# A change to a kernel

A Trainium2 kernel in raw Bass. Each change is traced through the code before it is run; then its result is given, and at the end why.

## The inputs

From the reference program:

~~~python
kernel_name = 'mk_macaron_d1_jaxref_r8_2dbc9f'
~~~

The reference program's inputs, by name, type and shape:

~~~text
L0_attn_q: float32 [2, 512, 512]
L0_attn_w_qkv: float32 [6144, 512]
L0_attn_w_dense: float32 [512, 4096]
L0_ffn_gate_w: float32 [16, 512]
L0_ffn_w_gate_up: float32 [16, 256, 512]
L0_ffn_w_down: float32 [16, 512, 128]
L0_ffn_shared_w_gate_up: float32 [1024, 512]
L0_ffn_shared_w_down: float32 [512, 512]
~~~

## The kernel

This version passes the check below. Parts that the changes do not touch are left out, as marked.

~~~python
from contextlib import ExitStack
from collections import namedtuple
import concourse.bass as bass
from concourse import mybir
F32 = mybir.dt.float32
F32R = mybir.dt.float32r
U32 = mybir.dt.uint32
I32 = mybir.dt.int32
ALU = mybir.AluOpType
ACT = mybir.ActivationFunctionType
AX_X = mybir.AxisListType.X
P = 128
BATCH, SEQ, HID = 2, 512, 512
TOK = BATCH * SEQ
TT = TOK // P
HC = HID // P
NEXP, INTER = 16, 128
NSH = 4
HALF = TT // BATCH
SLOTS = NSH * BATCH
BEFORE = 4
TILES = (2 * TOK + NEXP * (P - 1)) // P
# ... lines 23 to 28 left out
EARLY = (1, 8)
# ... lines 30 to 33 left out
KV, G, D = 8, 4, 128
ST = SEQ // P
SCORE_SCALE = float(D) ** -0.5
MASKED = -1.0e30
EPS = 1e-5
# ... lines 39 to 44 stand in the diff
        def sb(name, shape, dt, stack=keep):
            return stack.enter_context(nc.sbuf_tensor(name, shape, dt))
        def pair(name, shape, stack=keep):
            return [sb(f"{name}_hi", shape, F32R, stack), sb(f"{name}_lo", shape, F32R, stack)]
        def sem(name):
            return keep.enter_context(nc.semaphore(name))
        def sems(prefix, names):
            return namedtuple("Sems", names)(*[sem(f"{prefix}_{n}") for n in names.split()])
        bank = [keep.enter_context(nc.psum_tensor(f"bank{i}", [P, 512], F32)) for i in range(8)]
# ... lines 54 to 56 left out
        gw_raw = sb("gw_raw", [P, HC, NEXP], F32)
        gw = sb("gw", [P, HC, 2, NEXP], F32R)
# ... lines 59 to 69 left out
        earlier = sb("earlier", [P, NEXP, NEXP], F32)
# ... lines 71 to 73 left out
        rows = sb("rows", [P, TT, 2], U32)
# ... lines 75 to 84 left out
                scores = sb("logits", [P, TT, NEXP], F32, sub)
# ... lines 86 to 92 left out
                chosen = sb("chosen", [P, TT, NEXP], F32R, sub)
# ... lines 94 to 114 left out
        with ExitStack() as st:
            raw_q = sb("raw_q", [P, G, HC, D], F32, st)
            raw_kv = sb("raw_kv", [P, 2, HC, D], F32, st)
# ... lines 118 to 135 stand in the diff
            q_first = sb("q_first", [P, P], F32, st)
            k_first = [sb(f"k_first{b}", [P, P], F32, st) for b in range(2)]
            v_last = [sb(f"v_last{b}", [P, D], F32, st) for b in range(2)]
            pT_last = sb("pT_last", [P, P], F32, st)
# ... lines 140 to 145 stand in the diff
        consts = sems("consts", "mem ident below earlier counts fold ranks zero causal0 causal")
        NORMS = 3
# ... lines 148 to 155 stand in the diff
               for n in range(2)]
        tile_part = sems("tile_part", "front_hi front_lo front_mm back_hi back_lo x_lo")
        gathered = [sem(f"gathered{t}") for t in range(TT)]
# ... lines 159 to 165 stand in the diff
                return
            eng.wait_ge(s, value)
        ones_f = experts[:, (NEXP - 1) * FW + HID:(NEXP - 1) * FW + HID + P]
        below_f = experts[:, (NEXP - 1) * FW + HID + P:(NEXP - 1) * FW + HID + 2 * P]
        block = keep.enter_context(nc.Block())
# ... lines 171 to 191 left out
        def exists(s, first, last):
            return first <= s <= last if isinstance(s, int) else True
        def att_slots(eng, slot):
# ... lines 195 to 199 left out
            for k in range(8 + 1):
                slot(KV - 1, k)
# ... lines 202 to 210 stand in the diff
            return r if isinstance(u, int) and u >= UNITS - G else among[r]
        XPOS = (None, 2, 4, 6)
        def first_cuts(cut, first=0, last=2 + G):
            flat = "p c d -> p (c d)"
            for n, (w, raw) in enumerate([(wks, raw_kv[:, 0]), (wvs, raw_kv[:, 1])]
                                         + [(wqs[r], raw_q[:, r]) for r in range(G)]):
                if first <= n < last:
# ... lines 218 to 228 stand in the diff
                    cut(wvs[0][:].rearrange(flat), wvs[1][:].rearrange(flat), raw_kv[:, 1].rearrange(flat), base + 2)
# ... lines 230 to 236 stand in the diff
            def load_x(pair_at):
                s = (loaded.x0, loaded.x1, loaded.x2, loaded.x3)[pair_at]
                part = slice(2 * pair_at, 2 * pair_at + 2)
                sp.dma_start(x[:, part, :], xv[:, part, :]).then_inc(s, 16)
# ... lines 241 to 254 left out
            def feed_forward(n):
# ... lines 256 to 261 left out
                if n == 0:
                    load_x(2)
                    load_x(3)
# ... lines 265 to 276 stand in the diff
                    if n == 0 and e == 4:
                        load_shared(n, 2)
                    load_expert(e)
                if n == 1:
# ... lines 281 to 287 stand in the diff
                for k in range(4):
                    load_tile(n, 0, k)
                left = range(NEXP // 2 + EARLY[n], NEXP)
# ... lines 291 to 311 left out
                for k in range(TILES % 4):
                    if k == TILES % 4 - 2:
                        sp.wait_ge(moe[n].gu_mm, TILES)
# ... lines 315 to 317 left out
            sp.wait_ge(moe[0].y_mm, TILES)
            sp.dma_start(raw_kv[:], wkv[0]).then_inc(loaded.kv, 16)
# ... lines 320 to 331 stand in the diff
                sp.wait_ge(ffn[1].added, HALF * BEFORE + t + 1)
                sp.dma_start(out[t * P:(t + 1) * P, :], x[:, t, :]).then_inc(stored, 16)
            sp.wait_ge(stored, TT * 16)
        @block.gpsimd
        def _(pool):
# ... lines 337 to 364 left out
            def routed(n):
# ... lines 366 to 379 left out
                at, _ = places(pool, 0)
# ... lines 381 to 383 left out
            def feed_forward(n):
                if n == 1:
# ... lines 386 to 392 stand in the diff
                            out=x_rows, out_offset=bass.IndirectOffsetOnAxis(ap=rows[:, t, m:m + 1], axis=0),
                            in_=xn[:, t, :], in_offset=None).then_inc(route[n].scattered, 16)
# ... lines 395 to 407 left out
            def slot(g, k):
                u = 8 * g + k
                r = k % 4
                if exists(u, 0, UNITS - 1):
                    for i in (3, 2, 0, 1):
                        if i == 3:
                            wait(pool, att.inv, u + 1)
# ... lines 415 to 421 stand in the diff
            feed_forward(0)
# ... lines 423 to 426 left out
            nc.gpsimd.affine_select(out=causal[:, 384:512], in_=causal[:, 384:512], compare_op=ALU.is_ge, fill=MASKED,
                                    base=0, pattern=[[-1, P]], channel_multiplier=1).then_inc(consts.causal, 1)
# ... lines 429 to 431 left out
        def _(act):
            def roots(n, h):
                act.wait_ge(norm[n].var, h + 1)
                part = slice(HALF * h, HALF * h + HALF)
                nc.scalar.activation(root[:, part], rvar[:, part], ACT.Sqrt).then_inc(norm[n].root, 1)
            def turned_norm(n, h):
                for t in range(HALF * h, HALF * h + HALF):
                    act.wait_ge(norm[n].transposed, t + 1)
                    nc.scalar.activation(xnT[0][:, :, t * P:(t + 1) * P],
                                         bank[norm_bank(n, t)][:].rearrange("p (c t) -> p c t", c=HC),
                                         ACT.Copy).then_inc(norm[n].hi, 1)
# ... lines 443 to 526 left out
            def attention():
                def high_parts(g, k):
# ... lines 529 to 531 left out
                        act.wait_ge(att.proj_mm, PROJ_AHEAD + 7 * (2 * g) + XPOS[2] + 1)
# ... lines 533 to 542 stand in the diff
                        wait(act, att.pv_mm, u)
                    if n == 2:
                        nc.scalar.activation(pT_last[:], bank[b][:, hi_col - lo_col:hi_col - lo_col + P], ACT.Copy)
                    nc.scalar.activation(pT[0][:, lo_col:hi_col], bank[b][:, 0:hi_col - lo_col],
                                         ACT.Copy).then_inc(att.t_hi, 1)
# ... lines 548 to 557 left out
                def slot(g, k):
# ... lines 559 to 566 left out
                    if exists(u, 0, UNITS - 1):
                        for n, i in enumerate((3, 2, 0, 1)):
                            act.wait_ge(att.masked, 4 * u + n + 1)
# ... lines 570 to 575 stand in the diff
                        act.wait_ge(att.proj_mm, PROJ_AHEAD + 2)
                        key(1)
                    elif exists(u, 0, UNITS - 2):
                        turns = XPOS[1] if isinstance(u, int) and u == 1 else qpos(u, r)
# ... lines 580 to 589 stand in the diff
                            key(1 - b)
# ... lines 591 to 598 left out
                nc.scalar.activation(vT[:], bank[3][:], ACT.Copy).then_inc(att.v_first, 1)
                act.wait_ge(att.proj_mm, 3)
                query(bank[1])
                roots(1, 1)
                act.wait_ge(att.proj_mm, PROJ_AHEAD + 1)
# ... lines 604 to 620 stand in the diff
                shared(n, 0, 1)
# ... lines 622 to 647 left out
        def _(dve):
            def statistics(n, h):
                s = norm[n]
                part = slice(HALF * h, HALF * h + HALF)
                count = [(2 * HALF + 5) * (n * BATCH + h)]
                def then(ins):
                    count[0] += 1
                    ins.then_inc(norm_chain, 1)
                    dve.wait_ge(norm_chain, count[0])
# ... lines 657 to 663 stand in the diff
                    nc.vector.bn_stats(stats[:, t, :], x[:, t, :]).then_inc(norm_chain, 1)
                    count[0] += 1
                for t in range(HALF * h, HALF * h + HALF):
                    dve.wait_ge(norm_chain, count[0] - HALF + 1 + t % HALF)
                    nc.vector.bn_aggr(mv[:, t, :], stats[:, t, :]).then_inc(norm_chain, 1)
                count[0] += HALF
                dve.wait_ge(norm_chain, count[0])
                then(nc.vector.tensor_scalar(veps[:, part], mv[:, part, 1], EPS, None, ALU.add))
                nc.vector.reciprocal(rvar[:, part], veps[:, part]).then_inc(s.var, 1)
                return then
            def scaled(n, h, then):
                s = norm[n]
                part = slice(HALF * h, HALF * h + HALF)
                dve.wait_ge(s.root, h + 1)
                then(nc.vector.tensor_tensor(newt[:, part], root[:, part], root[:, part], ALU.mult))
                then(nc.vector.tensor_tensor(newt[:, part], newt[:, part], veps[:, part], ALU.mult))
                then(nc.vector.tensor_scalar(newt[:, part], newt[:, part], -0.5, 1.5, ALU.mult, ALU.add))
                then(nc.vector.tensor_tensor(rstd[:, part], newt[:, part], root[:, part], ALU.mult))
                for t in range(HALF * h, HALF * h + HALF):
                    nc.vector.tensor_scalar(xn[:, t, :], x[:, t, :], mv[:, t, 0:1], rstd[:, t:t + 1], ALU.subtract,
                                            ALU.mult).then_inc(s.mul, 1)
            def normalise(n, h):
                scaled(n, h, statistics(n, h))
            def turned_norm(n, h):
                s = norm[n]
                for t in range(HALF * h, HALF * h + HALF):
                    dve.wait_ge(s.hi, t + 1)
                    nc.vector.tensor_tensor(xnT[1][:, :, t * P:(t + 1) * P],
                                            bank[norm_bank(n, t)][:].rearrange("p (c t) -> p c t", c=HC),
                                            xnT[0][:, :, t * P:(t + 1) * P].bitcast(F32),
                                            ALU.subtract).then_inc(s.lo, 1)
# ... lines 695 to 778 left out
            def low(n, s):
                f = ffn[n]
                dve.wait_ge(f.act_hi, s + 1)
                nc.vector.tensor_tensor(ab_of(s)[1][:], sg[s % 2][:], ab_of(s)[0][:].bitcast(F32),
                                        ALU.subtract).then_inc(f.act_lo, 1)
# ... lines 784 to 831 left out
            def combine(n, t):
                for m in range(2):
                    for tile in (t, t + 1):
# ... lines 835 to 838 left out
                        nc.vector.scalar_tensor_tensor(out=x[:, tile, :], in0=yg[:, tile, m, :],
                                                       scalar=wtop[:, tile, m:m + 1], in1=x[:, tile, :],
                                                       op0=ALU.mult, op1=ALU.add).then_inc(moe[n].added, 1)
            def attention():
                def turned_lo(u, n, lo_col, hi_col, b):
                    dve.wait_ge(att.t_hi, 3 * u + n + 1)
                    nc.vector.tensor_tensor(pT[1][:, lo_col:hi_col], bank[b][:, 0:hi_col - lo_col],
# ... lines 846 to 851 stand in the diff
                    if exists(u, 0, UNITS - 1):
                        for n, (i, bk, c) in enumerate(((3, 3, 0), (2, 4, 0), (0, 4, 384), (1, 5, 0))):
# ... lines 854 to 856 left out
                            w = P * (i + 1)
# ... lines 858 to 866 stand in the diff
                    if exists(u, 1, UNITS):
                        turned_lo(u - 1, 2, COL[2], COL[3], 6)
                    if isinstance(u, int) and u == 0:
# ... lines 870 to 872 left out
                        low(kT[1][1][:], bank[0][:], kT[1][0][:], att.proj_out)
                    elif exists(u, 0, UNITS - 2):
# ... lines 875 to 888 stand in the diff
                            low(kT[1 - b][1][:], bank[0][:], kT[1 - b][0][:], att.proj_out)
                        if r == 2:
                            dve.wait_ge(att.proj_mm, PROJ_AHEAD + 7 * quad + XPOS[2] + 1)
# ... lines 892 to 904 left out
                nc.vector.tensor_tensor(vv[0][1][:, 0:3, :].rearrange("p c d -> p (c d)"), bank[0][:, 0:3 * P],
                                        vv[0][0][:, 0:3, :].bitcast(F32).rearrange("p c d -> p (c d)"),
# ... lines 907 to 916 stand in the diff
                    turned_norm(2 * n, 0)
# ... lines 918 to 926 stand in the diff
# ... lines 927 to 960 left out
        def _(pe):
            def turn_norm(n, h):
                if n == 0:
                    pe.wait_ge(consts.ident, 1)
                for t in range(HALF * h, HALF * h + HALF):
                    pe.wait_ge(norm[n].mul, t + 1)
                    if n != 1:
                        wait(pe, norm[n].lo, t - 3)
                    for c in range(HC):
                        last = nc.tensor.transpose(bank[norm_bank(n, t)][:, c * P:(c + 1) * P], xn[:, t, c * P:(c + 1) * P],
                                                   ident[:])
# ... lines 972 to 978 stand in the diff
                    for c in range(HC):
                        nc.tensor.matmul(bank[1 + 2 * b][0:2 * NEXP, :], gw[:, c].rearrange("p a e -> p (a e)"),
# ... lines 981 to 993 left out
            def first_gate_up(n):
                f = ffn[n]
                for m, (a, b) in enumerate(PARTS):
                    if m == 0:
                        pe.wait_ge(f.gu_hi, 1)
                        pe.wait_ge(norm[2 * n].hi, HALF)
                    elif m == 1:
                        pe.wait_ge(norm[2 * n].lo, HALF)
                    else:
# ... lines 1003 to 1009 stand in the diff
                        if m == 2:
                            last.then_inc(done, 1)
# ... lines 1012 to 1111 left out
            def attention():
# ... lines 1113 to 1126 left out
                def turn(par, j, b, at):
                    for i in range(j, ST):
# ... lines 1129 to 1151 stand in the diff
                    before = PROJ_AHEAD + 7 * quad
                    if exists(u, 0, UNITS - 1):
                        if isinstance(u, int) and u == 0:
                            pe.wait_ge(att.v_first, 1)
# ... lines 1156 to 1160 left out
                        for n, (bk, tiles) in enumerate(((3, ((3, 0),)), (4, ((2, 0), (0, 384))), (5, ((1, 0),)))):
# ... lines 1162 to 1164 left out
                            for i, c in tiles:
# ... lines 1166 to 1169 left out
                                for m, (a, z) in enumerate(PARTS):
# ... lines 1171 to 1202 stand in the diff
                            if j == ST - 1:
# ... lines 1204 to 1206 left out
                            for m, (a, z) in enumerate(PARTS):
                                last = nc.tensor.matmul(bank[1][:, j * P:SEQ], vv[bu][a][:, j, :],
                                                        pT[z][:, COL[j]:COL[j] + SEQ - j * P],
                                                        start=(j == 0 and m == 0), stop=False,
                                                        skip_group_check=True)
                        last.then_inc(att.pv_mm, 1)
                    if r and exists(u, 2, UNITS - 5):
# ... lines 1214 to 1220 stand in the diff
                        if r == 3:
                            turn_value(at)
                pe.wait_ge(norm[1].lo, HALF)
                pe.wait_ge(att.w_lo, 1)
# ... lines 1225 to 1227 left out
                pe.wait_ge(att.w_lo, 3)
                project(wqs[0], 0, 0, bank[1])
                pe.wait_ge(att.w_lo, 4)
                project(wqs[1], 0, 0, bank[2])
                pe.wait_ge(att.v_first, 1)
# ... lines 1233 to 1241 stand in the diff
            def feed_forward(n):
# ... lines 1243 to 1288 left out
    return dict(x=q.reshape(TOK, HID), ffn_w=ffn_w, gate_w=gate_w, wq=wq, wkv=wkv, wd=wd)
# ... lines 1290 to 1305 left out
~~~

## The check

Each version is built for the chip and then run in the instruction-level simulator with its race detector on. The run must end, and the outputs must be finite and agree with the reference within bounds. A version can fail by a data race, a semaphore race, a deadlock, NaN or inf, wrong values, a read of memory that it has not written, or a refusal by the build. The simulator fills memory that was never written with NaN and refuses most reads of bytes that still belong to an earlier tile.

## Change 1, to the kernel above

~~~diff
--- before.py
+++ after.py
@@ -39,6 +39,17 @@
 TRI = [P * i * (i + 1) // 2 for i in range(ST + 1)]
 COL = [0, 512, 896, 1152]
 PARTS = ((0, 0), (0, 1), (1, 0))
+PRODUCTS = ("a11", "s2", "s3", "a22", "a12", "s1", "s4")
+WEIGHT = {"a11": "b11", "s2": "t2", "s3": "t3", "a22": "t4", "a12": "b21", "s1": "t1", "s4": "b22"}
+BLOCK = {"a11": (0, 0), "s2": (0, 1), "s3": (1, 1), "a22": (1, 0), "a12": (0, 0), "s1": (1, 1), "s4": (0, 1)}
+FRESH = ("a11", "a12", "s1")
+NP = len(PRODUCTS)
+LEFT = ("a11", "a12", "a22", "s3", "s1", "s2", "s4")
+RIGHT = ("b11", "t3", "t1", "t2", "t4", "b21", "b22")
+SUMS = ("s3", "s1", "s2", "s4")
+DONE = (-8, -7, -5, -3, -1, 0, 2, 4)
+LAST = ("a11", "a12", "s2", "s1", "s3", "s4", "a22")
+LAST_BANK = {"a11": 3, "s2": 3, "s3": 3, "a22": 3, "a12": 1, "s1": 2, "s4": 2}
 def build(nc, x_in, ffn_w, gate_w, wq, wkv, wd, out):
     keep = ExitStack()
     with keep:
@@ -118,18 +129,30 @@
             raw_d = sb("raw_d", [P, G, HID], F32, st)
             with ExitStack() as sub:
                 yg = sb("yg", [P, TT, 2, HID], F32, sub)
-            oT = [[None] * G, [pair(f"oT1_{r}", [P, SEQ], st) for r in range(G)]]
-            pT = pair("pT", [P, TRI[ST]], st)
+            left1 = {i: pair(f"left1_{i}", [P, 2 * P], st) for i in PRODUCTS}
+            first_o = sb("first_o", [P, SEQ], F32, st)
+            pT = pair("pT", [P, COL[ST - 1]], st)
+            o_diff = sb("o_diff", [P, 2 * P], F32, st)
             sp_ = [sb(f"scores{p}", [P, TRI[ST]], F32, st) for p in range(2)]
             wqs = [pair(f"wqs{r}", [P, HC, D], st) for r in range(G)]
             wks = pair("wks", [P, HC, D], st)
             wvs = pair("wvs", [P, HC, D], st)
-            wds = [pair(f"wds{r}", [P, HID], st) for r in range(G)]
+            right = {i: pair(f"right_{i}", [P, 2, HID // 2], st) for i in ("b11", "t2", "t3", "t1")}
             kT = [pair("kT0", [P, SEQ], st), None]
             qT = pair("qT", [P, SEQ], st)
             kT[1] = pair("kT1", [P, SEQ], st)
-            oT[0][G - 1] = pair(f"oT0_{G - 1}", [P, SEQ], st)
-            oT[0][:G - 1] = [pair(f"oT0_{r}", [P, SEQ], st) for r in range(G - 1)]
+            left0 = [{}, {}]
+            def left_block(i, parities):
+                block = pair(f"left0_{i}_{len(parities)}{parities[0]}", [P, 2 * P], st)
+                for b in parities:
+                    left0[b][i] = block
+            for i in ("a22", "s3"):
+                left_block(i, (0, 1))
+            for i in ("a12", "s1", "s4"):
+                left_block(i, (0,))
+            for i in ("a11", "s2"):
+                left_block(i, (0, 1))
+            left_block("a12", (1,))
             vT = sb("vT", [P, SEQ], F32, st)
             vv = [pair(f"vv{b}", [P, ST, D], st) for b in range(2)]
             causal = sb("causal", [P, 512], F32, st)
@@ -140,6 +163,12 @@
             nmax = [sb(f"nmax{p}", [P, ST], F32, st) for p in range(2)]
             psumr = [sb(f"psumr{p}", [P, ST], F32, st) for p in range(2)]
             pinv = [sb(f"pinv{p}", [P, ST], F32, st) for p in range(2)]
+            for i in ("t4", "b21", "b22"):
+                right[i] = pair(f"right_{i}", [P, 2, HID // 2], st)
+            for i in ("s1", "s4"):
+                left_block(i, (1,))
+            raw_b = {f"b{j + 1}{c + 1}": raw_d[:, j::2, c * (HID // 2):(c + 1) * (HID // 2)] for j in range(2) for c in range(2)}
+            raw_b |= dict(t1=raw_b["b11"], t3=raw_b["b12"], t2=raw_b["b11"], t4=raw_b["b11"])
         x_rows = nc.dram_tensor("x_rows", [TILES * P, HID], F32).ap()
         y_rows = nc.dram_tensor("y_rows", [TILES * P, HID], F32).ap()
         loaded = sems("loaded", "x0 x1 x2 x3 gate q kv d")
@@ -148,8 +177,9 @@
         norm = [sems(f"norm{n}", "var root mul transposed hi lo") for n in range(NORMS)]
         norm_chain = sem("norm_chain")
         raw_loaded = [sem(f"raw_loaded{p}") for p in range(2)]
-        route = [sems(f"route{n}", "gate_hi gate_lo logits out turned sub exp chain chosen ranked table rows cleared scattered")
+        route = [sems(f"route{n}", "logits out turned sub exp chain chosen ranked table rows scattered")
                  for n in range(2)]
+        once = sems("once", "gate_hi gate_lo cleared")
         ffn = [sems(f"ffn{n}", "gu_hi gu_lo dn_hi dn_lo g_mm u_mm silu mul act_hi act_lo d_mm added")
                for n in range(2)]
         moe = [sems(f"moe{n}", "weights x_mm x_out gu_mm silu mul h_mm h_out y_mm y_out added")
@@ -159,7 +189,7 @@
         tile_in = [sem(f"tile_in{k}") for k in range(RING)]
         tile_out = [sem(f"tile_out{k}") for k in range(RING)]
         att = sems("att", "w_hi w_lo proj_mm proj_hi proj_out s_mm masked exp inv normed t_mm t_hi t_lo "
-                          "pv_mm pv_hi pv_lo o_mm added v_first")
+                          "pv_mm o_mm added v_first left_hi left_lo left_sum right_hi right_lo right_sum")
         stored = sem("stored")
         def wait(eng, s, value):
             if isinstance(value, int) and value <= 0:
@@ -202,9 +232,38 @@
         def att_tail(slot, first, last):
             for k in range(8 + first, 8 + last + 1):
                 slot(KV - 1, k)
-        def o_bank(u):
-            return bank[(0, 1, 2, 3)[u - UNITS - 1] if isinstance(u, int) and u > UNITS else 2]
         UNITS = KV * BATCH * G
+        def products(g, k):
+            u = 8 * g + k
+            if isinstance(u, int) and u > UNITS:
+                done = NP * (2 * KV - 1)
+                if u == UNITS + 1:
+                    return [(i, done + LAST.index(i), bank[LAST_BANK[i]]) for i in LAST]
+                return []
+            if not exists(u, 5, UNITS):
+                return []
+            first = 2 * ((k - 5) % 4)
+            done = 2 * NP * (g + k // 8) + DONE[k % 8]
+            return [(i, done + n, bank[0 if isinstance(u, int) and u >= UNITS - 1 and i in ("s1", "s4") else 2])
+                    for n, i in enumerate(PRODUCTS[first:first + 2])]
+        def quad_of(g, k):
+            return 2 * g + (k - 5) // 4
+        def left(i, head_pair, b):
+            return left1[i] if head_pair else left0[b][i]
+        def last_read(i, g, k, head_pair):
+            quad = 2 * g + (k - 1) // 4
+            b = (k - 1) // 4 % 2
+            back = 1 if head_pair or left0[0][i] is left0[1][i] else 2
+            return NP * (quad - back) + PRODUCTS.index(i) + 1
+        def evacuated(g, k):
+            quad, r = 2 * g + k // 4, k % 4
+            if r == 0:
+                return att.left_lo, 2 * NP * (quad - 1) + NP + 1
+            if r == 1:
+                return att.left_sum, 2 * len(SUMS) * quad
+            if r == 2:
+                return att.left_lo, 2 * NP * quad + 1
+            return att.left_sum, 2 * len(SUMS) * quad + len(SUMS)
         PROJ_AHEAD = 4
         QPOS = (0, 1, 3, 5)
         def qpos(u, r, among=QPOS):
@@ -218,11 +277,7 @@
                     cut(w[0][:].rearrange(flat), w[1][:].rearrange(flat), raw.rearrange(flat), n + 1)
         def cuts(g, k, cut):
             flat = "p c d -> p (c d)"
-            base = 6 + 10 * g
-            if k == 4:
-                for r in range(G):
-                    n = base + 3 + r if exists(8 * g + k, 0, UNITS - 9) else base + 1 + r
-                    cut(wds[r][0][:], wds[r][1][:], raw_d[:, r], n)
+            base = 6 + 6 * g
             if exists(8 * g + k, 0, UNITS - 9):
                 if k == 3:
                     cut(wks[0][:].rearrange(flat), wks[1][:].rearrange(flat), raw_kv[:, 0].rearrange(flat), base + 1)
@@ -230,7 +285,7 @@
                 if 4 <= k <= 7:
                     r = k - 4
                     cut(wqs[r][0][:].rearrange(flat), wqs[r][1][:].rearrange(flat), raw_q[:, r].rearrange(flat),
-                        base + 7 + r)
+                        base + 3 + r)
         @block.sync
         def _(sp):
             xv = x_in.rearrange("(t p) h -> p t h", p=P)
@@ -265,12 +320,12 @@
                     sp.dma_start(gw_raw[:], gate_w).then_inc(loaded.gate, 16)
                 load_shared(n, 1)
                 if n == 1:
-                    sp.wait_ge(att.o_mm, UNITS)
+                    sp.wait_ge(att.o_mm, 2 * KV * NP)
                 if n == 0:
                     sp.wait_ge(consts.zero, 1)
                     sp.dma_start(x_rows.rearrange("(j p) h -> p j h", p=P),
                                  experts[:, (NEXP - 1) * FW:(NEXP - 1) * FW + HID].unsqueeze(1).to_broadcast([P, TILES, HID])
-                                 ).then_inc(route[n].cleared, 16)
+                                 ).then_inc(once.cleared, 16)
                 def load_expert(e):
                     sp.dma_start(experts[:, e * FW:(e + 1) * FW], ffn_w[e]).then_inc(moe[n].weights, 16)
                 for e in range(NEXP // 2):
@@ -281,7 +336,7 @@
                     load_shared(n, 2)
                 sp.wait_ge(moe[n].weights, LOADED_HALF)
                 if n == 0:
-                    sp.wait_ge(route[n].cleared, 16)
+                    sp.wait_ge(once.cleared, 16)
                 for e in range(NEXP // 2, NEXP // 2 + EARLY[n]):
                     load_expert(e)
                 sp.wait_ge(route[n].scattered, 2 * TT * 16)
@@ -320,12 +375,12 @@
             sp.dma_start(raw_q[:], wq[0]).then_inc(loaded.q, 16)
             sp.dma_start(raw_d[:], wd[0]).then_inc(loaded.d, 16)
             with sp.Fori(1, KV) as g:
-                wait(sp, att.w_hi, 6 + 10 * (g - 1))
-                wait(sp, att.w_lo, 6 + 10 * (g - 1))
+                wait(sp, att.w_hi, 6 + 6 * (g - 1))
+                wait(sp, att.w_lo, 6 + 6 * (g - 1))
                 sp.dma_start(raw_kv[:], wkv[bass.ds(g, 1)].rearrange("a p k c d -> (a p) k c d")).then_inc(loaded.kv, 16)
                 sp.dma_start(raw_q[:], wq[bass.ds(g, 1)].rearrange("a p r c d -> (a p) r c d")).then_inc(loaded.q, 16)
-                wait(sp, att.w_hi, 6 + 10 * (g - 1) + 6)
-                wait(sp, att.w_lo, 6 + 10 * (g - 1) + 6)
+                wait(sp, att.right_hi, NP * g)
+                wait(sp, att.right_lo, NP * g)
                 sp.dma_start(raw_d[:], wd[bass.ds(g, 1)].rearrange("a p r h -> (a p) r h")).then_inc(loaded.d, 16)
             feed_forward(1)
             for t in range(TT):
@@ -386,7 +441,7 @@
                     low_gu(n, 0)
                 pool.wait_ge(route[n].rows, 1)
                 if n == 0:
-                    pool.wait_ge(route[n].cleared, 16)
+                    pool.wait_ge(once.cleared, 16)
                 for t in range(TT):
                     for m in range(2):
                         nc.gpsimd.indirect_dma_start(
@@ -415,7 +470,35 @@
                         s = sp_[k % 2][:, TRI[i]:TRI[i + 1]]
                         nc.gpsimd.tensor_tensor(s, s, pinv[k % 2][:, i:i + 1].to_broadcast([P, P * (i + 1)]),
                                                 ALU.mult).then_inc(att.normed, 1)
+                if 2 <= k <= 6:
+                    rights(g, k)
                 cuts(g, k, low_part)
+            def rights(g, k):
+                def low(i):
+                    n = RIGHT.index(i)
+                    pool.wait_ge(att.right_hi, NP * g + n + 1)
+                    if i in ("t1", "t2", "t3", "t4"):
+                        pool.wait_ge(att.right_sum, 4 * g + ("t1", "t3", "t2", "t4").index(i) + 1)
+                    nc.gpsimd.tensor_tensor(right[i][1][:], raw_b[i], right[i][0][:].bitcast(F32),
+                                            ALU.subtract).then_inc(att.right_lo, 1)
+                def combined(i, a, b):
+                    nc.gpsimd.tensor_tensor(raw_b[i], raw_b[a], raw_b[b], ALU.subtract).then_inc(att.right_sum, 1)
+                if k == 2:
+                    low("b11")
+                    combined("t1", "b12", "b11")
+                    combined("t3", "b22", "b12")
+                if k == 3:
+                    low("t3")
+                if k == 4:
+                    low("t1")
+                    combined("t2", "b22", "t1")
+                    low("t2")
+                if k == 5:
+                    combined("t4", "b21", "t2")
+                    low("t4")
+                if k == 6:
+                    low("b21")
+                    low("b22")
             def low_part(hi, lo, raw, count):
                 wait(pool, att.w_hi, count)
                 nc.gpsimd.tensor_tensor(lo, raw, hi.bitcast(F32), ALU.subtract).then_inc(att.w_lo, 1)
@@ -533,10 +616,37 @@
                     if 4 <= k <= 7 and exists(u, 0, UNITS - 9):
                         act.wait_ge(loaded.q, 16 * (g + 2))
                         act.wait_ge(att.proj_mm, PROJ_AHEAD + 7 * (2 * g + (k - 1) // 4) + QPOS[(k - 1) % 4] + 1)
-                    if k == 4:
+                    for i in {2: ("b11",), 3: ("t3",), 4: ("t1", "t2"), 5: ("t4",), 6: ("b21", "b22")}.get(k, ()):
+                        right_hi(g, i)
+                    cuts(g, k, high_part)
+                def right_hi(g, i):
+                    if i == "b11":
                         act.wait_ge(loaded.d, 16 * (g + 1))
-                        wait(act, att.o_mm, u - 4)
-                    cuts(g, k, high_part)
+                    if i in ("t1", "t2", "t3", "t4"):
+                        act.wait_ge(att.right_sum, 4 * g + ("t1", "t3", "t2", "t4").index(i) + 1)
+                    used = {w: n for n, w in enumerate(WEIGHT[p] for p in PRODUCTS)}[i]
+                    wait(act, att.o_mm, NP * (2 * g - 1) + used + 1)
+                    nc.scalar.activation(right[i][0][:], raw_b[i], ACT.Copy).then_inc(att.right_hi, 1)
+                def left_hi(g, k, i, src):
+                    head_pair, b = ((k - 1) // 2) % 2, (k - 1) // 4 % 2
+                    quad = 2 * g + (k - 1) // 4
+                    if i in SUMS:
+                        act.wait_ge(att.left_sum, len(SUMS) * (2 * quad + head_pair) + SUMS.index(i) + 1)
+                    wait(act, att.o_mm, last_read(i, g, k, head_pair))
+                    nc.scalar.activation(left(i, head_pair, b)[0][:], src, ACT.Copy).then_inc(att.left_hi, 1)
+                def heads(g, k):
+                    u = 8 * g + k
+                    act.wait_ge(att.pv_mm, u)
+                    if k % 2:
+                        wait(act, att.left_lo, NP * (4 * g + k // 2))
+                        nc.scalar.activation(first_o[:], bank[1][:], ACT.Copy)
+                        left_hi(g, k, "a11", bank[1][:, 0:2 * P])
+                    else:
+                        left_hi(g, k, "a12", bank[1][:, 0:2 * P])
+                        left_hi(g, k, "a22", bank[1][:, 2 * P:])
+                        left_hi(g, k, "s3", o_diff[:])
+                        left_hi(g, k, "s1", first_o[:, 2 * P:])
+                        left_hi(g, k, "s2", first_o[:, 0:2 * P])
                 def turned_hi(u, n, lo_col, hi_col, b):
                     act.wait_ge(att.t_mm, 3 * u + n + 1)
                     if n == 0:
@@ -570,6 +680,8 @@
                             s = sp_[par][:, TRI[i]:TRI[i + 1]]
                             nc.scalar.activation(s, s, ACT.Exp, bias=nmax[par][:, i:i + 1], scale=-1.0,
                                                  accum_out=psumr[par][:, i:i + 1]).then_inc(att.exp, 1)
+                    if r in (1, 3) and exists(u, 3, UNITS + 1):
+                        left_hi(g, k - 1, "s4", first_o[:, 0:2 * P])
                     if exists(u, 1, UNITS):
                         turned_hi(u - 1, 2, COL[2], COL[3], 6)
                     if isinstance(u, int) and u == 0:
@@ -580,10 +692,7 @@
                         act.wait_ge(att.proj_mm, PROJ_AHEAD + 7 * quad + turns + 1)
                         query(bank[0])
                     if exists(u, 1, UNITS):
-                        ru, bu = (k - 1) % 4, ((k - 1) // 4) % 2
-                        act.wait_ge(att.pv_mm, u)
-                        wait(act, att.o_mm, u - 1 - ru - 4)
-                        nc.scalar.activation(oT[bu][ru][0][:], bank[1][:], ACT.Copy).then_inc(att.pv_hi, 1)
+                        heads(g, k)
                     if r in (1, 3) and exists(u, 2, UNITS - 5):
                         act.wait_ge(att.proj_mm, PROJ_AHEAD + 7 * quad + XPOS[r] + 1)
                         if r == 1:
@@ -604,17 +713,18 @@
                 value(0)
                 turned_norm(1, 1)
                 att_slots(act, slot)
+                att_tail(slot, 1, 1)
             def feed_forward(n):
                 roots(2 * n, 0)
                 if n == 1:
                     turned_norm(2 * n, 0)
-                    act.wait_ge(att.o_mm, UNITS - HALF)
+                    act.wait_ge(att.o_mm, NP * (2 * KV - 1) + 1)
                 cut_gu(n, 0)
                 if n == 0:
                     turned_norm(2 * n, 0)
                 if n == 0:
                     act.wait_ge(loaded.gate, 16)
-                    nc.scalar.activation(gw[:, :, 0, :], gw_raw[:], ACT.Copy).then_inc(route[n].gate_hi, 1)
+                    nc.scalar.activation(gw[:, :, 0, :], gw_raw[:], ACT.Copy).then_inc(once.gate_hi, 1)
                 roots(2 * n, 1)
                 cut_dn(n, 0)
                 turned_norm(2 * n, 1)
@@ -657,7 +767,7 @@
                 if n == 1:
                     dve.wait_ge(ffn[0].added, HALF * (BEFORE + 1 + h))
                 if n == 2:
-                    dve.wait_ge(att.added, UNITS - HALF * (1 - h))
+                    dve.wait_ge(att.added, NP * (2 * KV - 1 + h))
                 for t in range(HALF * h, HALF * h + HALF):
                     if n == 0 and t % 2 == 0:
                         dve.wait_ge((loaded.x0, loaded.x1, loaded.x2, loaded.x3)[t // 2], 16)
@@ -846,6 +956,40 @@
                                             pT[0][:, lo_col:hi_col].bitcast(F32), ALU.subtract).then_inc(att.t_lo, 1)
                 def low(dst, src, hi, s):
                     nc.vector.tensor_tensor(dst, src, hi.bitcast(F32), ALU.subtract).then_inc(s, 1)
+                def add_product(product, b):
+                    i, before, o_bank = product
+                    half, c = BLOCK[i]
+                    part = x[:, 4 * b + 2 * half:4 * b + 2 * half + 2, c * (HID // 2):(c + 1) * (HID // 2)]
+                    dve.wait_ge(att.o_mm, before + 1)
+                    nc.vector.tensor_tensor(part, o_bank[:].rearrange("p (t c) -> p t c", t=2), part,
+                                            ALU.add).then_inc(att.added, 1)
+                def left_lo(g, k, i, src):
+                    head_pair, b = ((k - 1) // 2) % 2, (k - 1) // 4 % 2
+                    quad = 2 * g + (k - 1) // 4
+                    dve.wait_ge(att.left_hi, NP * (2 * quad + head_pair) + LEFT.index(i) + 1)
+                    if i in SUMS:
+                        dve.wait_ge(att.left_sum, len(SUMS) * (2 * quad + head_pair) + SUMS.index(i) + 1)
+                    block = left(i, head_pair, b)
+                    nc.vector.tensor_tensor(block[1][:], src, block[0][:].bitcast(F32),
+                                            ALU.subtract).then_inc(att.left_lo, 1)
+                def left_sum(dst, a, z, op):
+                    nc.vector.tensor_tensor(dst, a, z, op).then_inc(att.left_sum, 1)
+                def heads(g, k):
+                    u = 8 * g + k
+                    dve.wait_ge(att.pv_mm, u)
+                    if k % 2:
+                        left_lo(g, k, "a11", bank[1][:, 0:2 * P])
+                        return
+                    first, second = first_o[:, 0:2 * P], first_o[:, 2 * P:]
+                    done = len(SUMS) * (4 * g + k // 2 - 1)
+                    dve.wait_ge(att.left_hi, NP * (4 * g + k // 2 - 1) + 1)
+                    left_sum(o_diff[:], first, second, ALU.subtract)
+                    dve.wait_ge(att.left_hi, NP * (4 * g + k // 2 - 1) + LEFT.index("a22") + 1)
+                    left_sum(second, bank[1][:, 2 * P:], second, ALU.add)
+                    left_lo(g, k, "a12", bank[1][:, 0:2 * P])
+                    dve.wait_ge(att.left_sum, done + 2)
+                    left_sum(first, second, first, ALU.subtract)
+                    left_lo(g, k, "a22", bank[1][:, 2 * P:])
                 def slot(g, k):
                     u, par, r, b = 8 * g + k, k % 2, k % 4, (k // 4) % 2
                     quad = 2 * g + k // 4
@@ -858,9 +1002,17 @@
                             nc.vector.tensor_tensor_reduce(sp_[par][:, TRI[i]:TRI[i + 1]], bank[bk][:, c:c + w],
                                                            causal[:, 512 - w:512], -SCORE_SCALE, 3.0e38, ALU.add,
                                                            ALU.min, nmax[par][:, i:i + 1]).then_inc(att.masked, 1)
+                    late = r in (1, 3) and exists(u, 3, UNITS + 1)
+                    if late:
+                        for i, src in (("s3", o_diff[:]), ("s1", first_o[:, 2 * P:]), ("s2", first_o[:, 0:2 * P])):
+                            left_lo(g, k - 1, i, src)
+                        left_sum(first_o[:, 0:2 * P], bank[1][:, 0:2 * P], first_o[:, 0:2 * P], ALU.subtract)
                     if exists(u, 1, UNITS):
                         turned_lo(u - 1, 0, COL[0], COL[1], 6)
                         turned_lo(u - 1, 1, COL[1], COL[2], 7)
+                    todo = products(g, k)
+                    if r and todo and exists(u, 0, UNITS):
+                        add_product(todo.pop(0), b=(k - 5) // 4 % 2)
                     if exists(u, 0, UNITS - 1):
                         dve.wait_ge(att.exp, 4 * u + 4)
                         nc.vector.reciprocal(pinv[par][:], psumr[par][:]).then_inc(att.inv, 1)
@@ -875,14 +1027,12 @@
                         turns = 2 if isinstance(u, int) and u == 1 else qpos(u, r, (0, 1, 3, 4))
                         dve.wait_ge(att.proj_hi, 3 + 6 * quad + turns + 1)
                         low(qT[1][:, P:], bank[0][:, P:], qT[0][:, P:], att.proj_out)
-                    if exists(u, 5, UNITS + 4):
-                        tile = (3, 4, 5, 6, 7, 0, 1, 2)[k % 8]
-                        dve.wait_ge(att.o_mm, u - 4)
-                        nc.vector.tensor_tensor(x[:, tile, :], o_bank(u)[:], x[:, tile, :], ALU.add).then_inc(att.added, 1)
+                    if late:
+                        left_lo(g, k - 1, "s4", first_o[:, 0:2 * P])
+                    for product in todo:
+                        add_product(product, b=(k - 5) // 4 % 2)
                     if exists(u, 1, UNITS):
-                        ru, bu = (k - 1) % 4, ((k - 1) // 4) % 2
-                        dve.wait_ge(att.pv_hi, u)
-                        low(oT[bu][ru][1][:], bank[1][:], oT[bu][ru][0][:], att.pv_lo)
+                        heads(g, k)
                     if exists(u, 2, UNITS - 5):
                         if r == 1:
                             dve.wait_ge(att.proj_hi, 3 + 6 * quad + 2 + 1)
@@ -907,10 +1057,9 @@
                                         ALU.subtract).then_inc(att.proj_out, 2)
                 turned_norm(1, 1)
                 att_slots(dve, slot)
+                att_tail(slot, 1, 1)
                 normalise(2, 0)
-                att_tail(slot, 1, 2)
                 turned_norm(2, 0)
-                att_tail(slot, 3, 4)
             def feed_forward(n):
                 if n == 0:
                     normalise(2 * n, 0)
@@ -918,9 +1067,9 @@
                     low_gu(n, 0)
                 normalise(2 * n, 1)
                 if n == 0:
-                    dve.wait_ge(route[n].gate_hi, 1)
+                    dve.wait_ge(once.gate_hi, 1)
                     nc.vector.tensor_tensor(gw[:, :, 1, :], gw_raw[:], gw[:, :, 0, :].bitcast(F32),
-                                            ALU.subtract).then_inc(route[n].gate_lo, 1)
+                                            ALU.subtract).then_inc(once.gate_lo, 1)
                 turned_norm(2 * n, 1)
                 low_dn(n, 0)
                 shared(n, 0, 1)
@@ -972,7 +1121,7 @@
                     last.then_inc(norm[n].transposed, 1)
             def router(n):
                 if n == 0:
-                    pe.wait_ge(route[n].gate_lo, 1)
+                    pe.wait_ge(once.gate_lo, 1)
                     pe.wait_ge(consts.fold, 2)
                 for b in range(BATCH):
                     pe.wait_ge(norm[2 * n].lo, HALF * (b + 1))
@@ -1003,7 +1152,10 @@
                         pe.wait_ge(f.gu_lo, 1)
                     for half, done in ((0, f.g_mm), (1, f.u_mm)):
                         if n == 1 and m == 0:
-                            pe.wait_ge(att.added, UNITS - 3 + 2 * half)
+                            if half == 0:
+                                pe.wait_ge(att.added, NP * (2 * KV - 1))
+                            else:
+                                pe.wait_ge(att.added, NP * (2 * KV - 1) + LAST.index("s4") + 1)
                         for c in range(HC):
                             last = nc.tensor.matmul(bank[2 * half][:], wgu[a][:, c, half, :], xnT[b][:, c, 0:SEQ],
                                                     start=(m == 0 and c == 0), stop=(m == 2 and c == HC - 1))
@@ -1129,23 +1281,29 @@
                         last = nc.tensor.transpose(bank[b][:, at + (i - j) * P:at + (i - j + 1) * P],
                                                    sp_[par][:, TRI[i] + j * P:TRI[i] + (j + 1) * P], ident[:])
                     return last
-                def dense(g, u, k):
-                    if exists(u, 5, UNITS + 4):
-                        r = k % 4
-                        ob = (0, 1, 1, 1, 1, 0, 0, 0)[k % 8]
-                        tile = (r - 1) % 4
-                        wait(pe, att.added, UNITS - HALF if isinstance(u, int) and u > UNITS else u - 5)
+                def dense(product, g, k):
+                    i, before, o_bank = product
+                    quad, b = quad_of(g, k), (k - 5) // 4 % 2
+                    n = RIGHT.index(WEIGHT[i])
+                    pe.wait_ge(att.right_lo, NP * (quad // 2 if isinstance(quad, int) else g - (k < 5)) + n + 1)
+                    pe.wait_ge(att.left_lo, 2 * NP * quad + NP + LEFT.index(i) + 1)
+                    fresh = i in FRESH
+                    if isinstance(before, int) and before > NP * (2 * KV - 1):
+                        chain = [p for p in LAST if LAST_BANK[p] == LAST_BANK[i] and LAST.index(p) < LAST.index(i)]
+                        for p in chain[-1:]:
+                            pe.wait_ge(att.added, NP * (2 * KV - 1) + LAST.index(p) + 1)
+                    elif not isinstance(before, int) or o_bank is bank[2] or i == "s4":
+                        wait(pe, att.added, before)
+                    for half in range(2):
                         m = 0
-                        for h in range(G):
-                            if k == 5:
-                                pe.wait_ge(att.w_lo, 6 + 10 * g + (3 if exists(u, 0, UNITS - 9) else 1) + h)
-                            if r == 1 and h == G - 1:
-                                pe.wait_ge(att.pv_lo, u - 1)
+                        for head_pair in range(2):
                             for a, z in PARTS:
-                                last = nc.tensor.matmul(o_bank(u)[:], oT[ob][h][a][:, tile * P:(tile + 1) * P],
-                                                        wds[h][z][:], start=(m == 0), stop=(m == 3 * G - 1))
+                                last = nc.tensor.matmul(o_bank[:, half * 2 * P:(half + 1) * 2 * P],
+                                                        left(i, head_pair, b)[a][:, half * P:(half + 1) * P],
+                                                        right[WEIGHT[i]][z][:, head_pair], start=(fresh and m == 0),
+                                                        stop=(m == 5), skip_group_check=True)
                                 m += 1
-                        last.then_inc(att.o_mm, 1)
+                    last.then_inc(att.o_mm, 1)
                 def slot(g, k):
                     u, par, r, b = 8 * g + k, k % 2, k % 4, (k // 4) % 2
                     quad = 2 * g + k // 4
@@ -1171,32 +1329,46 @@
                                     last = nc.tensor.matmul(bank[bk][:, c:c + P * (i + 1)], qT[a][:, i * P:(i + 1) * P],
                                                             kT[b][z][:, 0:P * (i + 1)], start=(m == 0), stop=(m == 2))
                             last.then_inc(att.s_mm, 1)
+                    todo = products(g, k)
+                    if isinstance(u, int) and u == UNITS:
+                        dense(todo.pop(), g, k)
                     if exists(u, 1, UNITS):
                         pe.wait_ge(att.normed, 4 * u)
                         wait(pe, att.t_lo, 3 * (u - 1))
                         turn(1 - par, 0, 6, 0).then_inc(att.t_mm, 1)
                         turn(1 - par, 1, 7, 0).then_inc(att.t_mm, 1)
+                    if isinstance(u, int) and u == UNITS:
+                        dense(products(g, k + 1)[0], g, k + 1)
+                    if r and todo and exists(u, 0, UNITS):
+                        dense(todo.pop(0), g, k)
                     if isinstance(u, int) and u == 0:
                         pe.wait_ge(norm[1].lo, TT)
                         project(wks, 1, PROJ_AHEAD)
                     elif exists(u, 0, UNITS - 2):
                         if k == 7:
-                            pe.wait_ge(att.w_lo, 6 + 10 * g + 7)
+                            pe.wait_ge(att.w_lo, 6 + 6 * g + 3)
                         elif k < 3:
-                            wait(pe, att.w_lo, 6 + 10 * (g - 1) + 8 + k)
+                            wait(pe, att.w_lo, 6 + 6 * (g - 1) + 4 + k)
                         turns = XPOS[1] if isinstance(u, int) and u == 1 else qpos(u, r)
                         project(wqs[(k + 1) % 4], ((k + 1) // 4) % 2, before + turns)
-                    if isinstance(u, int) and u >= UNITS - 1:
-                        dense(g, u, k)
+                    if isinstance(u, int) and u == UNITS - 1:
+                        dense(todo.pop(0), g, k)
+                    if isinstance(u, int) and u > UNITS:
+                        for product in todo[1:]:
+                            if product[0] == "s1":
+                                turn_norm(2, 0)
+                            dense(product, g, k)
+                        todo = []
                     if exists(u, 1, UNITS):
                         pe.wait_ge(att.t_lo, 3 * (u - 1) + 1)
                         turn(1 - par, 2, 6, 0)
                         turn(1 - par, 3, 6, 256).then_inc(att.t_mm, 1)
-                    if not isinstance(u, int) or u < UNITS - 1:
-                        dense(g, u, k)
+                    for product in todo:
+                        dense(product, g, k)
                     if exists(u, 1, UNITS):
                         bu = ((k - 1) // 4) % 2
-                        wait(pe, att.pv_lo, u - 1)
+                        if exists(u, 2, UNITS):
+                            pe.wait_ge(*evacuated(g, k))
                         for j in range(ST):
                             if j != 3:
                                 pe.wait_ge(att.t_lo, 3 * (u - 1) + j + 1)
@@ -1214,7 +1386,7 @@
                         at = before + XPOS[r]
                         if r == 1:
                             if k == 5:
-                                pe.wait_ge(att.w_lo, 6 + 10 * g + 2)
+                                pe.wait_ge(att.w_lo, 6 + 6 * g + 2)
                             project(wks, 1 - b, at)
                         if r == 2:
                             project(wvs, 1 - b, at)
@@ -1233,9 +1405,7 @@
                 turn_value(1)
                 turn_norm(1, 1)
                 att_slots(pe, slot)
-                att_tail(slot, 1, 2)
-                turn_norm(2, 0)
-                att_tail(slot, 3, 4)
+                att_tail(slot, 1, 1)
             def keep_busy(count):
                 for _ in range(count):
                     nc.tensor.transpose(bank[0][:, 0:P], ident[:], ident[:])
~~~

### Trace

1. Hunks in diff order.
 - Tables: seven-product schedule; BLOCK, FRESH, LAST, LAST_BANK.
 - SBUF: oT and wds go; left0, left1, right, first_o, o_diff arrive; pT narrows from 1280 to 1152 columns.
 - Semaphores: `once` replaces three per-route names; att loses pv_hi, pv_lo and gains six.
 - Helpers: products, last_read, evacuated.
 - cuts: base step 10 becomes 6; wds cuts go.
 - SP: new o_mm count; raw_d reload waits on right_hi and right_lo.
 - Pool: rights, forming t1..t4 in place in raw_d.
 - ACT: right_hi, left_hi, heads.
 - DVE: add_product, left_lo, left_sum, heads.
 - PE: dense per product, banks 2, 0, 3, 1; the tail shortens to one slot.

2. Algebra. Pool forms t1=b12-b11, t3=b22-b12, t2=b22-t1, t4=b21-t2. DVE forms s3=a11-a21, s1=a22+a21, s2=s1-a11, s4=a12-s2. Intended sums: c11=a11·b11+a12·b21; u2=a11·b11+s2·t2 for block (0,1); u3=u2+s3·t3 for (1,1); u3+a22·t4 for (1,0); s1·t1 added to (1,1); s1·t1+s4·b22 added to (0,1). This is Winograd's form and is right, provided a bank keeps its running sum from a11 through s2 and s3 to a22, and from s1 to s4.

3. pT width. Could column range 1152:1280 still be used? `turned_hi(u - 1, 2, COL[2], COL[3], 6)` writes 896:1152, and the fourth block goes to `pT_last`. PV treats it apart with `if j == ST - 1:`; the lines of that branch are left out, so no fault can be rested on it.

4. Space. oT1 loses 16 KiB; left1, first_o and o_diff take 14+2+1; pT loses 1; wds and right both 16; oT0 and the first left0 blocks both 16; three later right pairs add 12 and two left pairs 4. Growth is 16 KiB per partition. The total cannot be formed from the printed lines. Semaphores: minus 6, plus 3, minus 2, plus 6, net one more.

5. Right operands. Is raw b11 overwritten too soon? `low("b11")` waits on right_hi, which follows ACT's read, before `combined("t1", ...)`. t2 overwrites t1 after low("t1") waited on ACT's copy; t4 likewise after low("t2"). right_sum order t1,t3,t2,t4 matches the index tuple, and RIGHT order matches the slots k=2..6. ACT's reuse at g=1, b11: NP*(2-1)+0+1=8, product a11 of quad 1, issued at k=1, before slot k=2. For t3 the count is 10, s3 at k=2, before k=3. raw_d reload waits for NP*g on both semaphores. These waits hold.

6. Left operands. ACT emits a11 on odd k, then a12,a22,s3,s1,s2 on even k and s4 in the following slot before the next a11: LEFT order. DVE emits a11; a12,a22; s3,s1,s2; s4: the same. first_o is rewritten only after `wait(act, att.left_lo, NP * (4 * g + k // 2))`, e.g. 7 at g=0,k=3, so the whole first pair is finished. DVE's update of `second` waits for left_hi a22, whose ACT queue position follows a11's and the first_o copy. s4's in-place write follows left_lo of s2, which waited on left_hi of s2. No unordered overlap between engines appears.

7. bank[1] reuse. PV at k=4 (r=0, quad 1): left_lo 0+7+1=8, the second pair's a11. PV at k=5: left_sum 8, both pairs' four sums, the last reading bank[1]. DVE issues that sum early in slot 5, so no cycle arises. ACT and DVE alternate through left_hi before touching the same columns in the odd case; in the even case DVE's first bank[1] read is gated by a22.

8. Product counts. k=5,6,7 give 14g+0,2,4; k=0 of the next trip gives 14(g+1)-8=14g+6. Quad 1: k=1 gives 7, k=4 gives 13. At the end, u=63 does a12 (bank 2) and s1 (bank 0), u=64 does s4 in bank 0, then LAST from 105; a11 of LAST is issued at u=64 on PE, ahead of slot 65's `todo[1:]`. Counts agree with BLOCK order, and `wait(pe, att.added, before)` separates DVE's read of bank 2 from the next product.

9. Accumulation bits in dense. The lines:
 `for half in range(2):` `m = 0` ...
 `o_bank[:, half * 2 * P:(half + 1) * 2 * P]` ... `start=(fresh and m == 0)`.
 The output has 256 fp32 columns per half, so both halves lie in one 2 KiB bank, on the same 128 partitions. Does a second start in that bank harm the first half? The Trainium skill's page "PSUM — Partial Sum Buffer" states that a first-flag matmul clears the written bits over the whole bank in the written quadrants, whichever bytes it writes, leaving data in place; a later matmul without the flag overwrites where the bit is clear.

10. Running a11 of quad 0 (k=5, bank 2), which is FRESH. half 0, m=0: start, bits cleared everywhere, columns 0:256 set; m=1..5 add. half 1, m=0: start again; all bits of the bank clear, 0:256 included; 256:512 set; m=1..5 add. The data in 0:256 is a11·b11 and DVE adds it to block (0,0) correctly, but those bits are now clear.

11. Next, s2, not fresh, no start. half 0, m=0: bits of 0:256 are clear, so the matmul overwrites a11·b11 and sets them; m=1..5 add. Columns 0:256 hold s2·t2 alone. half 1: bits set, 256:512 hold a11·b11+s2·t2. DVE adds both to block (0,1). s3 and a22 continue from that state: columns 0:256 lack a11·b11 in (1,1) and (1,0) too.

12. Can anything restore the bits? Between a11 and s2 only DVE touches bank 2, and the skill says VectorE writes neither set nor clear bits; here it only reads. No printed matmul to bank 2 comes between. `skip_group_check=True` removes a check that might have objected. For contrast, PV in bank[1] uses a single `start=(j == 0 and m == 0)` covering all 512 columns, so it is not exposed to this.

13. The pair s1, s4 repeats it: s1's second-half start clears the bits of 0:256, and s4 overwrites s1·t1 there. In (0,1) the first 128 tokens of a half therefore lack both a11·b11 and s1·t1. The same happens in the final bank 3 and bank 2 chains. Values stay finite: every missing term is a lost summand, not unwritten memory.

14. Weighing. The fault in steps 9–13 occurs on every schedule, in all 16 quads, and misses full-size products from the output projection, far beyond rounding. No race, cycle or illegal operand was found in the printed lines; the SBUF growth of 16 KiB remains an unclosed but weaker risk. The forecast is that the run ends with finite but wrong output.

Verdict before the run: it gives wrong values (chance of passing: 10 in 100).

### Result

The version failed with a data race.

~~~text
PsumBankConflict: PSUM bank conflict (core 0): PE WRITE(bank1) and the earlier DVE READ(bank1) both use PSUM bank 1, partitions 0-31, and nothing orders them: the earlier instruction is DVE instruction #1843 and engine PE is only synchronized with DVE instructions through #1841.
Prior Instruction I-7473 : DVE TensorTensor wait:S[att_left_hi]>=220 out=[dt.float32r@left1_a22_lo_set:[[256, 128], [1, 256]]] in=[dt.float32@bank1_set+256:[[512, 128], [1, 256]], dt.float32@left1_a22_hi_set:[[256, 128], [1, 256]]] op=AluOpType.subtract  update:S[att_left_lo]++1
Current Instruction I-12655 :  PE Matmult wait:S[att_left_lo]>=219 out=[dt.float32@bank1_set:[[512, 128], [1, 256]]] in=[dt.float32r@right_b21_hi_set:[[512, 128], [1, 256]], dt.float32r@left0_a12_11_hi_set:[[256, 128], [1, 128]]] start_tensor_calc=True stop_tensor_calc=False tile_size=(128, 128) tile_position=(0, 0) 
~~~

## Trying a fix

PE's a12 of the last quad starts bank 1 after left_lo 219. DVE's read for a22 waits left_hi 220, and slot 65 still forms s4 from bank 1. `LAST_BANK` put a12 there with only its operand wait. The bank needs left_sum 2·4·16 = 128: in DVE order that s4 sum follows every other bank 1 read.

Two later faults are mended as well. In slot 65 PE's `turn_norm(2, 0)` before s1 awaits norm mul, which DVE issues only after adding s1 and the rest: a cycle. It moves behind the products, matching DVE's order. Steps 9 to 13 found the second half's start clearing the first half's written bits; only half 0 may start.

~~~diff
--- before.py
+++ after.py
@@ -1291,4 +1291,6 @@
                     if isinstance(before, int) and before > NP * (2 * KV - 1):
                         chain = [p for p in LAST if LAST_BANK[p] == LAST_BANK[i] and LAST.index(p) < LAST.index(i)]
+                        if o_bank is bank[1]:
+                            pe.wait_ge(att.left_sum, 2 * len(SUMS) * KV * BATCH)
                         for p in chain[-1:]:
                             pe.wait_ge(att.added, NP * (2 * KV - 1) + LAST.index(p) + 1)
@@ -1301,5 +1303,6 @@
                                 last = nc.tensor.matmul(o_bank[:, half * 2 * P:(half + 1) * 2 * P],
                                                         left(i, head_pair, b)[a][:, half * P:(half + 1) * P],
-                                                        right[WEIGHT[i]][z][:, head_pair], start=(fresh and m == 0),
+                                                        right[WEIGHT[i]][z][:, head_pair],
+                                                        start=(fresh and half == 0 and m == 0),
                                                         stop=(m == 5), skip_group_check=True)
                                 m += 1
@@ -1356,7 +1359,6 @@
                     if isinstance(u, int) and u > UNITS:
                         for product in todo[1:]:
-                            if product[0] == "s1":
-                                turn_norm(2, 0)
                             dense(product, g, k)
+                        turn_norm(2, 0)
                         todo = []
                     if exists(u, 1, UNITS):
~~~

Count 128 comes from DVE's slot 65 before any add of `LAST`, so the new wait closes the race without a cycle. PE then issues all seven products, DVE adds them and normalises, and the transposes follow. With one start per bank, half 1 overwrites cleared bits and later products accumulate in both halves. No storage is added. The remaining risk is a further tail hazard in left-out feed-forward code, or rounding beyond the bounds. Chance of passing: 66 in 100.

The patched version failed with a data race.

~~~text
RaceCondition: Single-core race (core 0)
READ(x) without proper synchronization with prior op WRITE(x) which is DVE instruction #1849, but this READ is only synchronized with DVE instructions through #1847.
Prior Instruction I-7488 : DVE TensorTensor wait:S[att_o_mm]>=106 out=[dt.float32@x_set+2048:[[4096, 128], [512, 2], [1, 256]]] in=[dt.float32@bank3_set:[[512, 128], [1, 512]], dt.float32@x_set+2048:[[4096, 128], [512, 2], [1, 256]]] op=AluOpType.add  update:S[att_added]++1
Current Instruction I-7490 : DVE TensorTensor wait:S[att_o_mm]>=107 out=[dt.float32@x_set+2048:[[4096, 128], [512, 2], [1, 256]]] in=[dt.float32@bank1_set:[[512, 128], [1, 512]], dt.float32@x_set+2048:[[4096, 128], [512, 2], [1, 256]]] op=AluOpType.add  update:S[att_added]++1
~~~

### A second try, on top of the first

The bank 1 fault is gone: the a12 product now runs and reaches its add. Another fault that it hid now shows, and the first patch did not address it. The message pairs two DVE adds to the same bytes of `x`: a11's, waiting o_mm 106, and a12's, waiting o_mm 107. Both have `BLOCK` (0, 0) and stand next to each other in `LAST`. PE gives a12 no wait on a11's add, so 107 says nothing of it; DVE is known done only through #1847, while a11's add is #1849. The change set this off by ordering `LAST` so.

The same slip stands between s1 and s3, both (1, 1): s3's PE wait covers only s2's add. Each add of `LAST` must therefore wait for the adds before it, in `add_product`, which covers both pairs.

~~~diff
--- before.py
+++ after.py
@@ -961,4 +961,6 @@
                     half, c = BLOCK[i]
                     part = x[:, 4 * b + 2 * half:4 * b + 2 * half + 2, c * (HID // 2):(c + 1) * (HID // 2)]
+                    if isinstance(before, int) and before > NP * (2 * KV - 1):
+                        dve.wait_ge(att.added, before)
                     dve.wait_ge(att.o_mm, before + 1)
                     nc.vector.tensor_tensor(part, o_bank[:].rearrange("p (t c) -> p t c", t=2), part,
~~~

Counts 106 to 111 are each supplied by the add directly before on DVE, so every read of `x` in the tail follows the finished write and no cycle can form. Earlier adds in bank 2 are already separated through PE's wait on added. The remaining risk lies after the tail, in left-out feed-forward code, and in the values, which no run has compared yet. Chance of passing: 70 in 100.

The patched version passed the check.

The run confirms the ordering in bank 1 and in `x`, and outputs within bounds; no chip ran it. It cures the fault. The moved `turn_norm(2, 0)` gives up its place among the tail's products, and neither that move nor the start change was tested alone. "Each add of `LAST` must therefore wait" is too wide: of the adds that return to a block an earlier add of `LAST` wrote, only a12 and s3 lacked a wait that covers that add; s4's is covered by s3's wait on s2's add, and s2, s1 and a22 return to no such block.

## Why change 1 failed

The Trainium skill's PSUM page gives the first rule: two engines must be ordered per bank and quadrant. A TensorE write overlapping a VectorE read there raises an error and mostly corrupts the read, so a chip is exposed too (not run). Before the change, the tail's first product waited for `att.pv_lo, u - 1`, DVE's last read of bank 1.

For the second fault, the skill's VectorE page says program order does not make a read after a write on the same engine safe. In the old order, eight consecutive additions took eight different `x[:, tile, :]`, so no addition followed directly on one to the same tile.

The trace in hindsight. Step 7 checked bank 1 only for PV's reuse. Step 8 listed the last chain but cleared it with "`wait(pe, att.added, before)` separates DVE's read of bank 2 from the next product". That wait stands in the `elif`, which every LAST product after a11 skips; for a12, `chain` is empty. Listing bank 1's readers after a12's own operand wait would have shown the gap.

Step 14's "No race, cycle" is false on both counts by the printed lines, and so is its forecast that the run ends. Step 1 noted the shorter tail without comparing PE's `turn_norm(2, 0)` before s1 with DVE's `normalise(2, 0)` after the whole tail.

Steps 9 to 13 name a separate fault that agrees with the skill's zero-region rule, and the patched version removes it. Its effect alone was not run; step 14 ranked it first, but the conflict stopped the run before any values were compared. No step asked about DVE's back-to-back additions to one block of `x`, which the second run then showed for a11 and a12.

To carry over. When a new schedule writes a PSUM bank that other engines evacuate in several reads, compute the writer's semaphore targets and check that they cannot all be reached before the last of those reads has finished, not only the one that produces the writer's operand. Evaluate branch-dependent waits for the special last items separately, and check that updates of one SBUF block on one engine are ordered by a semaphore wait, directly or through another engine, or by an explicit drain.
